# Start-up handshake of the routed-expert tail: semaphores for the initial slot ids and the cleared residual buffer

A Trainium2 kernel in raw Bass, reviewed for correctness before it was run.

## The reference

~~~python
import numpy as np
import jax
import jax.numpy as jnp
def _softmax(x, axis=-1):
    return jax.nn.softmax(x, axis=axis)
def _gelu(x):
    return jax.nn.gelu(x, approximate=True)
def _silu(x):
    return jax.nn.silu(x)
def _sigmoid(x):
    return jax.nn.sigmoid(x)
def _layernorm(x, axis=-1, eps=1e-05):
    m = jnp.mean(x, axis=axis, keepdims=True)
    v = jnp.var(x, axis=axis, keepdims=True)
    return (x - m) / jnp.sqrt(v + eps)
def _scatter_add(tgt, idx, src, axis=0):
    return tgt.at[idx].add(src)
def _segment_sum(src, seg, n):
    return jax.ops.segment_sum(src, seg, n)
kernel_name = 'mk_flamingo_gated_d1_seqx_r4_858551'
def setup_inputs(seed: int=0):
    np.random.seed(seed)
    _w = jnp.asarray
    def _rec_inputs():
        import jax
        import jax.numpy as jnp
        _rk = jax.random.key(seed)
        x = 0.0002417 + 0.9998 * jax.random.normal(jax.random.fold_in(_rk, 1), (4, 512, 256), jnp.float32)
        _lenS = 512 - jax.random.randint(jax.random.fold_in(_rk, 7), (4,), 0, max(1, 512 // 4) + 1, jnp.int32)
        _lenS2 = 512 - jax.random.randint(jax.random.fold_in(_rk, 8), (4,), 0, max(1, 512 // 4) + 1, jnp.int32)
        _ctx_1024P = jax.random.normal(jax.random.fold_in(_rk, 11), (4, 16, 256), jnp.float32)
        _ctx_1024c = jax.random.dirichlet(jax.random.fold_in(_rk, 511), 0.3 * jnp.ones((16,), jnp.float32), (4, 512))
        _ctx_1024t = jnp.einsum('bsk,bkd->bsd', _ctx_1024c, _ctx_1024P)
        _ctx_1024t = _ctx_1024t * jax.lax.rsqrt(jnp.mean(jnp.square(_ctx_1024t)) + 1e-12) * 0.953939
        ctx_1024 = 7.22013e-05 + 1.00017 * (_ctx_1024t + 0.3 * jax.random.normal(jax.random.fold_in(_rk, 611), (4, 512, 256), jnp.float32))
        _validS = jnp.arange(512)[None, :] < _lenS[:, None]
        _validS2 = jnp.arange(512)[None, :] < _lenS2[:, None]
        _causal = jnp.tril(jnp.ones((512, 512), dtype=bool))
        mask_Bx1x1xS2_if0 = jnp.where(jnp.ones((4, 1, 1, 512), dtype=bool), 0, 1).astype(jnp.int32)
        _g = jax.random.normal(jax.random.fold_in(_rk, 9001), (2, 1), jnp.float32)
        _g = jnp.sign(_g) * jnp.maximum(jnp.abs(_g), 1.0) + (_g == 0) * 1.0
        g_xattn = _g[0]
        g_ffn = _g[1]
        return (x, ctx_1024, mask_Bx1x1xS2_if0, g_xattn, g_ffn)
    x, ctx_1024, mask_Bx1x1xS2_if0, g_xattn, g_ffn = _rec_inputs()
    def _L0_xattn_setup():
        import jax, jax.numpy as jnp
        import numpy as np
        B, S, D_MODEL, H = (4, 512, 256, 16)
        DEPTH = D_MODEL // H
        def _split_heads(x):
            Bc = x.shape[0]
            return x.reshape(Bc, -1, H, DEPTH).transpose(0, 2, 1, 3)
        key = jax.random.key(seed)
        ks = jax.random.split(key, 12)
        inp = {'v': jax.random.normal(ks[0], (B, S, D_MODEL), jnp.float32), 'k': jax.random.normal(ks[1], (B, S, D_MODEL), jnp.float32), 'q': jax.random.normal(ks[2], (B, S, D_MODEL), jnp.float32), 'mask': jnp.zeros((B, 1, 1, S), jnp.int32), 'wq': jax.random.normal(ks[3], (D_MODEL, D_MODEL), jnp.float32) / np.sqrt(D_MODEL), 'bq': jnp.zeros((D_MODEL,), jnp.float32), 'wk': jax.random.normal(ks[4], (D_MODEL, D_MODEL), jnp.float32) / np.sqrt(D_MODEL), 'bk': jnp.zeros((D_MODEL,), jnp.float32), 'wv': jax.random.normal(ks[5], (D_MODEL, D_MODEL), jnp.float32) / np.sqrt(D_MODEL), 'bv': jnp.zeros((D_MODEL,), jnp.float32), 'gqw': 0.1 * jax.random.normal(ks[6], (S, 1), jnp.float32), 'gkw': 0.1 * jax.random.normal(ks[7], (S, 1), jnp.float32), 'wo': jax.random.normal(ks[8], (D_MODEL, D_MODEL), jnp.float32) / np.sqrt(D_MODEL), 'bo': jnp.zeros((D_MODEL,), jnp.float32)}
        return inp
    _L0_xattn_all = _L0_xattn_setup()
    _L0_xattn_in = {k: v for k, v in _L0_xattn_all.items() if k in ('wq', 'bq', 'wk', 'bk', 'wv', 'bv', 'gqw', 'gkw', 'wo', 'bo')}
    del _L0_xattn_all
    def _L0_ffn_setup():
        import jax, jax.numpy as jnp
        import numpy as np
        D_MODEL = 256
        N_HEAD = 16
        HEAD_DIM = D_MODEL // N_HEAD
        D_FF = 1024
        N_EXPERTS = 4
        EPS = 1e-05
        def _layer_norm(x, gamma, beta):
            mu = jnp.mean(x, axis=-1, keepdims=True)
            var = jnp.mean((x - mu) ** 2, axis=-1, keepdims=True)
            return (x - mu) / jnp.sqrt(var + EPS) * gamma + beta
        key = jax.random.key(seed)
        ks = jax.random.split(key, 20)
        f32 = jnp.float32
        sc = 1.0 / np.sqrt(D_MODEL)
        scf = 1.0 / np.sqrt(D_FF)
        return {'src': jax.random.normal(ks[0], (4, 128, D_MODEL), f32), 'Wq': jax.random.normal(ks[1], (D_MODEL, D_MODEL), f32) * sc, 'bq': jnp.zeros((D_MODEL,), f32), 'Wk': jax.random.normal(ks[2], (D_MODEL, D_MODEL), f32) * sc, 'bk': jnp.zeros((D_MODEL,), f32), 'Wv': jax.random.normal(ks[3], (D_MODEL, D_MODEL), f32) * sc, 'bv': jnp.zeros((D_MODEL,), f32), 'Wo': jax.random.normal(ks[4], (D_MODEL, D_MODEL), f32) * sc, 'bo': jnp.zeros((D_MODEL,), f32), 'router_w': jax.random.normal(ks[5], (D_MODEL, 1), f32) * 0.05, 'router_b': jnp.zeros((1,), f32), 'W1': jax.random.normal(ks[6], (N_EXPERTS, D_MODEL, D_FF), f32) * sc, 'b1': jnp.zeros((N_EXPERTS, D_FF), f32), 'W2': jax.random.normal(ks[7], (N_EXPERTS, D_FF, D_MODEL), f32) * scf, 'b2': jnp.zeros((N_EXPERTS, D_MODEL), f32), 'ln1_g': jnp.ones((D_MODEL,), f32), 'ln1_b': jnp.zeros((D_MODEL,), f32), 'ln2_g': jnp.ones((D_MODEL,), f32), 'ln2_b': jnp.zeros((D_MODEL,), f32)}
    _L0_ffn_all = _L0_ffn_setup()
    _L0_ffn_in = {k: v for k, v in _L0_ffn_all.items() if k in ('Wq', 'bq', 'Wk', 'bk', 'Wv', 'bv', 'Wo', 'bo', 'router_w', 'router_b', 'W1', 'b1', 'W2', 'b2', 'ln1_g', 'ln1_b', 'ln2_g', 'ln2_b')}
    del _L0_ffn_all
    return {'x': x, 'ctx_1024': ctx_1024, 'mask_Bx1x1xS2_if0': mask_Bx1x1xS2_if0, 'g_xattn': g_xattn, 'g_ffn': g_ffn, 'L0_xattn_wq': _L0_xattn_in['wq'], 'L0_xattn_bq': _L0_xattn_in['bq'], 'L0_xattn_wk': _L0_xattn_in['wk'], 'L0_xattn_bk': _L0_xattn_in['bk'], 'L0_xattn_wv': _L0_xattn_in['wv'], 'L0_xattn_bv': _L0_xattn_in['bv'], 'L0_xattn_gqw': _L0_xattn_in['gqw'], 'L0_xattn_gkw': _L0_xattn_in['gkw'], 'L0_xattn_wo': _L0_xattn_in['wo'], 'L0_xattn_bo': _L0_xattn_in['bo'], 'L0_ffn_Wq': _L0_ffn_in['Wq'], 'L0_ffn_bq': _L0_ffn_in['bq'], 'L0_ffn_Wk': _L0_ffn_in['Wk'], 'L0_ffn_bk': _L0_ffn_in['bk'], 'L0_ffn_Wv': _L0_ffn_in['Wv'], 'L0_ffn_bv': _L0_ffn_in['bv'], 'L0_ffn_Wo': _L0_ffn_in['Wo'], 'L0_ffn_bo': _L0_ffn_in['bo'], 'L0_ffn_router_w': _L0_ffn_in['router_w'], 'L0_ffn_router_b': _L0_ffn_in['router_b'], 'L0_ffn_W1': _L0_ffn_in['W1'], 'L0_ffn_b1': _L0_ffn_in['b1'], 'L0_ffn_W2': _L0_ffn_in['W2'], 'L0_ffn_b2': _L0_ffn_in['b2'], 'L0_ffn_ln1_g': _L0_ffn_in['ln1_g'], 'L0_ffn_ln1_b': _L0_ffn_in['ln1_b'], 'L0_ffn_ln2_g': _L0_ffn_in['ln2_g'], 'L0_ffn_ln2_b': _L0_ffn_in['ln2_b']}
def reference(x, ctx_1024, mask_Bx1x1xS2_if0, g_xattn, g_ffn, L0_xattn_wq, L0_xattn_bq, L0_xattn_wk, L0_xattn_bk, L0_xattn_wv, L0_xattn_bv, L0_xattn_gqw, L0_xattn_gkw, L0_xattn_wo, L0_xattn_bo, L0_ffn_Wq, L0_ffn_bq, L0_ffn_Wk, L0_ffn_bk, L0_ffn_Wv, L0_ffn_bv, L0_ffn_Wo, L0_ffn_bo, L0_ffn_router_w, L0_ffn_router_b, L0_ffn_W1, L0_ffn_b1, L0_ffn_W2, L0_ffn_b2, L0_ffn_ln1_g, L0_ffn_ln1_b, L0_ffn_ln2_g, L0_ffn_ln2_b):
    import jax
    import jax.numpy as jnp
    def _L0_xattn_ref(v, k, q, mask, wq, bq, wk, bk, wv, bv, gqw, gkw, wo, bo):
        import jax, jax.numpy as jnp
        import numpy as np
        B, S, D_MODEL, H = (4, 512, 256, 16)
        DEPTH = D_MODEL // H
        def _split_heads(x):
            Bc = x.shape[0]
            return x.reshape(Bc, -1, H, DEPTH).transpose(0, 2, 1, 3)
        qh = _split_heads(q @ wq + bq)
        kh = _split_heads(k @ wk + bk)
        vh = _split_heads(v @ wv + bv)
        qh = qh * gqw
        gq = jnp.sum(qh, axis=2, keepdims=True)
        kh = kh * gq * gkw
        gk = jnp.sum(kh, axis=2, keepdims=True)
        out = vh * gk + qh
        out = out.transpose(0, 2, 1, 3).reshape(out.shape[0], -1, D_MODEL)
        return out @ wo + bo
    def _L0_ffn_ref(src, Wq, bq, Wk, bk, Wv, bv, Wo, bo, router_w, router_b, W1, b1, W2, b2, ln1_g, ln1_b, ln2_g, ln2_b):
        import jax, jax.numpy as jnp
        import numpy as np
        D_MODEL = 256
        N_HEAD = 16
        HEAD_DIM = D_MODEL // N_HEAD
        D_FF = 1024
        N_EXPERTS = 4
        EPS = 1e-05
        def _layer_norm(x, gamma, beta):
            mu = jnp.mean(x, axis=-1, keepdims=True)
            var = jnp.mean((x - mu) ** 2, axis=-1, keepdims=True)
            return (x - mu) / jnp.sqrt(var + EPS) * gamma + beta
        B, T, _ = src.shape
        q = (src @ Wq + bq).reshape(B, T, N_HEAD, HEAD_DIM)
        k = (src @ Wk + bk).reshape(B, T, N_HEAD, HEAD_DIM)
        v = (src @ Wv + bv).reshape(B, T, N_HEAD, HEAD_DIM)
        scale = HEAD_DIM ** (-0.5)
        scores = jnp.einsum('bqhd,bkhd->bhqk', q, k) * scale
        probs = jax.nn.softmax(scores, axis=-1)
        attn = jnp.einsum('bhqk,bkhd->bqhd', probs, v).reshape(B, T, D_MODEL)
        attn = attn @ Wo + bo
        x = _layer_norm(src + attn, ln1_g, ln1_b)
        keys = (x @ router_w + router_b)[..., 0]
        expert_idx = jnp.remainder(jnp.floor(keys).astype(jnp.int32), N_EXPERTS)
        ff_out = jnp.zeros_like(x)
        for e in range(N_EXPERTS):
            h = jax.nn.relu(x @ W1[e] + b1[e])
            y = h @ W2[e] + b2[e]
            ff_out = ff_out + jnp.where((expert_idx == e)[..., None], y, 0.0)
        return _layer_norm(x + ff_out, ln2_g, ln2_b)
    x = x + jnp.tanh(g_xattn[0]) * _L0_xattn_ref(ctx_1024, ctx_1024, _layernorm(x, axis=-1), mask_Bx1x1xS2_if0, L0_xattn_wq, L0_xattn_bq, L0_xattn_wk, L0_xattn_bk, L0_xattn_wv, L0_xattn_bv, L0_xattn_gqw, L0_xattn_gkw, L0_xattn_wo, L0_xattn_bo)
    x = x + jnp.tanh(g_ffn[0]) * _L0_ffn_ref(_layernorm(x, axis=-1), L0_ffn_Wq, L0_ffn_bq, L0_ffn_Wk, L0_ffn_bk, L0_ffn_Wv, L0_ffn_bv, L0_ffn_Wo, L0_ffn_bo, L0_ffn_router_w, L0_ffn_router_b, L0_ffn_W1, L0_ffn_b1, L0_ffn_W2, L0_ffn_b2, L0_ffn_ln1_g, L0_ffn_ln1_b, L0_ffn_ln2_g, L0_ffn_ln2_b)
    return x
_drawn_inputs = setup_inputs
def setup_inputs(seed=0):
    import zlib
    import numpy as np
    out = dict(_drawn_inputs(seed))
    spreads = {'L0_xattn_bq': (0.0, 0.646),
     'L0_xattn_bk': (0.0, 0.1),
     'L0_xattn_bv': (0.0, 0.1),
     'L0_xattn_bo': (0.0, 0.1),
     'L0_ffn_bq': (0.0, 0.367),
     'L0_ffn_bk': (0.0, 2.0),
     'L0_ffn_bv': (0.0, 0.1),
     'L0_ffn_bo': (0.0, 0.1),
     'L0_ffn_b1': (0.0, 0.493),
     'L0_ffn_b2': (0.0, 0.35),
     'L0_ffn_ln1_g': (1.0, 0.2),
     'L0_ffn_ln1_b': (0.0, 0.1),
     'L0_ffn_ln2_g': (1.0, 0.2),
     'L0_ffn_ln2_b': (0.0, 0.27)}
    factors = {}
    for name, (base, spread) in spreads.items():
        noise = np.random.default_rng([zlib.crc32(name.encode()), seed]).standard_normal(out[name].shape)
        drawn = base * np.exp(spread * noise) if base else spread * noise
        out[name] = jnp.asarray(drawn.astype(out[name].dtype))
    for name, factor in factors.items():
        out[name] = (out[name] * factor).astype(out[name].dtype)
    return out
~~~

## The kernel before

This version failed with a semaphore race:

~~~text
SemaphoreRace: Pool (I-825) waits for semaphore $207 x0_ready >= 1, which can be met by Pool (I-805) (incremented it to 1) and also by DVE (I-3505) (incremented it to 2): on hardware the wait may pass after either.
~~~

Parts that the change does not touch are left out, as marked.

~~~python
import numpy as np
import concourse.bass as bass
from concourse import mybir
from contextlib import ExitStack
fp32 = mybir.dt.float32
fp32r = mybir.dt.float32r
int32 = mybir.dt.int32
uint32 = mybir.dt.uint32
ALU = mybir.AluOpType
ACT = mybir.ActivationFunctionType
AX = mybir.AxisListType
def gated_block_kernel(nc, x, ctx, g_xattn, g_ffn, wq, bq, wk, bk, wv, bv, gqw, gkw, wo, bo,
                       Wq, Bq, Wk, Bk, Wv, Bv, Wo, Bo, router_w, router_b, W1, b1, W2, b2,
                       ln1_g, ln1_b, ln2_g, ln2_b, out):
    B, S, D = x.shape
    H = 16
    DH = D // H
    E, _, F = W1.shape
    P = 128
    TT = S // P
    KD = D // P
    NT = B * TT
    NTOK = B * S
    NF = F // P
    EPS = 1e-5
    SCALE = DH ** -0.5
    G = 4
    HG = H // G
    SLOT = 256
    SA = SLOT // P
    MAXS = NTOK // SLOT + E - 1
    COLS = (MAXS + 1) * SA
    PAD = 2 * NTOK
    qk_dram = nc.dram_tensor("qk_dram", (4, 2, P, S), fp32, kind="Internal").ap()
    m_dram = nc.dram_tensor("m_dram", (2, 32, 4, 32), fp32, kind="Internal").ap()
    x1_dram = nc.dram_tensor("x1_dram", (NTOK, D), fp32, kind="Internal").ap()
    res_dram = nc.dram_tensor("res_dram", (NTOK, D), fp32, kind="Internal").ap()
    xf_dram = nc.dram_tensor("xf_dram", (NTOK, D), fp32, kind="Internal").ap()
    es = ExitStack()
    with es:
        def sb(name, shape, dt=fp32):
            return es.enter_context(nc.sbuf_tensor(name, shape, dt))
        def psum(name, shape):
            return es.enter_context(nc.psum_tensor(name, shape, fp32))
        def sem(name):
            return es.enter_context(nc.semaphore(name))
# ... lines 47 to 83 left out
        with ExitStack() as attention:
            def att(name, shape, dt=fp32):
                return attention.enter_context(nc.sbuf_tensor(name, shape, dt))
# ... lines 87 to 95 left out
            HL = att("HL", [P, 4, 2, S], fp32r)
            QS = att("QS", [P, H // 2, S], fp32r)
            KS = att("KS", [P, H // 2, S], fp32r)
# ... lines 99 to 122 left out
        token_id = sb("token_id", [P, NT])
        slot_x = sb("slot_x", [P, SA, D])
        slot_z = sb("slot_z", [P, SA, D])
        slot_xb = sb("slot_xb", [P, SA, D])
        slot_x1 = sb("slot_x1", [P, SA, D])
        hi_hot = sb("hi_hot", [P, 2, NT, COLS], fp32r)
        hi_f = sb("hi_f", [P, NT])
        ids, load_ids = sb("ids", [P, COLS], int32), sb("load_ids", [P, COLS], int32)
        ids_now, load_now, load_next_ids = sb("ids_now", [P, SA], int32), sb("load_now", [P, SA], int32), sb("load_next_ids", [P, SA], int32)
        r_int, r_int2 = sb("r_int", [P, NT], int32), sb("r_int2", [P, NT], int32)
        r_f = sb("r_f", [P, NT])
        onehot, upto, place = sb("onehot", [P, E, NT]), sb("upto", [P, E, NT]), sb("place", [P, E, NT])
        n_over = sb("n_over", [P, E, NTOK // SLOT])
        n_slots, ends, base = sb("n_slots", [P, E]), sb("ends", [P, E]), sb("base", [P, E])
        ends_i = sb("ends_i", [P, E], int32)
        pos_f = sb("pos_f", [P, NT])
        pos_i, lo_i = sb("pos_i", [P, NT], int32), sb("lo_i", [P, NT], int32)
        out_rows = out.rearrange("b s d -> (b s) d")
        amax = [psum(f"amax{i}", [P, 512]) for i in range(3)]
        sc, side = [[psum(f"{n}{i}", [P, 512]) for i in range(2)] for n in ("sc", "side")]
        pv = psum("pv", [P, 512])
        SEMS = {}
        def sems(names):
            return [SEMS.setdefault(n, sem(n)) for n in names.split()]
        x_loaded, c_loaded, w_loaded, W_loaded, gates_loaded = sems("x_loaded c_loaded w_loaded W_loaded gates_loaded")
        pool_ready, stack_ready, v1_ready, consts_ready, gates_ready = sems("pool_ready stack_ready v1_ready consts_ready gates_ready")
        bn_done, ve_done = sems("bn_done ve_done")
        mv_done, rstd_done = sems("mv_done0 mv_done1 mv_done2"), sems("rstd_done0 rstd_done1 rstd_done2")
        rg_done, xg_done, csum_done, g4_done, gk_done, t1_done, o_done, xb_done, x1_done, src_done, res_done = sems(
            "rg_done xg_done csum_done g4_done gk_done t1_done o_done xb_done x1_done src_done res_done")
        xT_full, cT_full, gv_full, Q_full, V_full, Y_full, sT_full, qk_full, v_full, O_full, A_full = sems(
            "xT_full cT_full gv_full Q_full V_full Y_full sT_full qk_full v_full O_full A_full")
        xT_done, cT_done, sT_done, hi_done, lo_done, v_done, max_done, mneg_done, mT_done = sems(
            "xT_done cT_done sT_done hi_done lo_done v_done max_done mneg_done mT_done")
        m_stored, x1_stored, res_stored, xf_stored, r_loaded = sems("m_stored x1_stored res_stored xf_stored r_loaded")
        m_loaded, qk_stored, stack_loaded = sems("m_loaded0 m_loaded1"), sems("qk_stored0 qk_stored1 qk_stored2 qk_stored3"), sems("stack0 stack1 stack2 stack3")
        sc_full, exp_done, pv_done, av_done, rec_done, an_done, aT_done = sems("sc_full exp_done pv_done av_done rec_done an_done aT_done")
        r_done, dot_done, xn_done, xfm_done, xf_done, keys_ready = sems("r_done dot_done xn_done xfm_done xf_done keys_ready")
        w2_loaded, route_step, onehot_done, counts_full, ends_ready, tok_id = sems(
            "w2_loaded route_step onehot_done counts_full ends_ready tok_id")
        slot_x_loaded, slot_x1_loaded, slot_ids, slot_free, xb_ready, slot_out, out_stored, slot_T, slot_xh, slot_xT_done = sems(
            "slot_x_loaded slot_x1_loaded slot_ids slot_free xb_ready slot_out out_stored slot_T slot_xh slot_xT_done")
        hot_done, ids_full, ids_ready = sems("hot_done ids_full ids_ready")
        hid_full, hid_done, hid_split, slot_mv, slot_ve, slot_rstd, z_step, y_full, y_free, w_high, w_split_dve, x0_ready, w_early, xg1_done, x1b_done, early_split, xf_last = sems(
            "hid_full hid_done hid_split slot_mv slot_ve slot_rstd z_step y_full y_free w_high w_split_dve x0_ready w_early xg1_done x1b_done early_split xf_last")
        av_v = av[:, :].rearrange("p (n d) -> p n d", d=32)
        pool_passed, dve_passed = sems("pool_passed dve_passed")
        W_LOADS, W_LOADS2 = 2 + 5 + 8 + 1 + 4, 3 + 16
        CONSTS = 12
        POOL_CONSTS = 6
        EARLY_LOADS, W2_LOADS = KD + 2 * 2, (E - 1) * KD + 2 * (E - 2) + 2
        TOK_CONSTS = 6
        def pair_of(g, hh):
            return 2 * g + hh // 2, hh % 2
        def maximum_of(m):
            return m // 16, m // 8 % 2, m // 2 % 4, 1 - m % 2
        def rows_of(c, n):
            return slice(64 * c, 64 * c + n)
        UNITS = 16 * G
        AHEAD = 24
        PV_AFTER = 5
        BLOCKS = {-92: ("cT", 0, 0), -90: ("cT", 1, 0), -89: ("xT", 0, 0), -88: ("xT", 1, 0), -82: ("gv", 0, 0),
                  -81: ("Q", 0, 0), -80: ("Q", 0, 1), -78: ("V", 0, 0), -77: ("V", 0, 1), -76: ("Q", 1, 0), -74: ("Q", 1, 1), -73: ("V", 1, 0), -72: ("V", 1, 1),
                  -68: ("Y", 0, 0), -66: ("Y", 0, 1), -65: ("Y", 1, 0), -64: ("Y", 1, 1), -50: ("sT", 0, 0), -49: ("sT", 1, 0),
                  -46: ("q", 0, 0), -45: ("q", 0, 1), -44: ("q", 1, 0), -42: ("q", 1, 1), -41: ("k", 0, 0), -40: ("k", 0, 1), -38: ("k", 1, 0), -37: ("k", 1, 1),
                  -36: ("v", 0, 0), -34: ("v", 0, 1), -33: ("v", 1, 0), -32: ("v", 1, 1), 72: ("O", 0, 0), 74: ("O", 0, 1), 75: ("O", 1, 0), 76: ("O", 1, 1)}
        EVICT = {-91: ("cT", 0), -89: ("cT", 1), -88: ("xT", 0), -87: ("xT", 1), -49: ("sT", 0), -48: ("sT", 1),
                 -44: ("q", 0), -41: ("q", 1), -39: ("k", 0), -36: ("k", 1)}
        VECTOR = {-103: (("x", 0),), -101: (("x", 1),), -100: (("x", 2),), -98: (("x", 3), ("x", TT)),
                  -93: (("scale", 0),), -92: (("scale", 1),), -91: (("scale", 2), ("scale", 3)), -88: (("cT", 0),), -86: (("cT", 1),), -81: (("gv", 0),),
                  -79: (("Q", 0),), -76: (("V", 0),), -73: (("Q", 1),), -71: (("V", 1),), -65: (("Y", 0),), -64: (("x1", 0),), -62: (("x1", 1),),
                  -63: (("Y", 1),), -61: (("x1", 2),), -60: (("x1", 3), ("x1", TT)), -56: (("src", 0), ("src", 1)), -54: (("src", 2), ("src", 3)),
                  -43: (("q", 0),), -40: (("q", 1),), -38: (("k", 0),), -35: (("k", 1),), -33: (("v", 0),), -31: (("v", 1),),
                  75: (("O", 0),), 76: (("r", 0),), 77: (("O", 1),), 78: (("r", 1),), 79: (("r", 2),), 80: (("r", 3), ("r", TT)),
                  81: (("dot", 0),), 83: (("dot", 1),), 86: (("dot", 2),), 96: (("dot", 3),), 111: (("xn", 0), ("xn", 1)), 113: (("xn", 2), ("xn", 3))}
        VECTOR.update({16 * g + 18 + i: ((part, g),) for g in range(G) for i, part in ((0, "av"), (1, "rec")) + (((4, "aT"),) if g % 2 else ())})
        QUEUE = {-117: ("load", 0), -42: ("store", 0), -39: ("store", 1), -37: ("store", 2), -34: ("store", 3),
                 -31: ("stack", 0), -22: ("stack", 1), -10: ("stack", 2), 2: ("stack", 3)}
        QUEUE.update({16 * g - 8: ("maxima", g) for g in range(G)})
        GPSIMD = {-98: "ln0", -90: "bias", -59: "ln1", -53: "x1", -47: "residual", 80: "ln2", 113: "xf"}
        GPSIMD.update({16 * g + 20: ("an", g) for g in range(G)})
        FIRST_LAYERS = {14 + 14 * i: i for i in range(E * KD)}
        EARLY = [(w, part) for w in (0, 1, 3) for part in range(2)]
        SPLITS = {202 + 4 * i: i for i in range(2 * 3)}
        SECOND_LAYERS = {144 + 10 * i: i for i in range(2 * E)}
        BEGIN = -54
        END = B * UNITS
        OVER = 7
        FIRST_PART = [("cT", 0), ("cT", 1), ("xT", 0), ("xT", 1), ("gv", 0), ("Q", 0), ("V", 0), ("Q", 1), ("V", 1), ("Y", 0), ("Y", 1)]
        LEAD = FIRST_PART + [("sT", 0), ("sT", 1), ("q", 0), ("q", 1), ("k", 0), ("k", 1), ("v", 0), ("v", 1)]
# ... lines 213 to 225 left out
        def sp_program(sp):
# ... lines 227 to 291 left out
            def load_first(e, k):
                sp.dma_start(W1_sb[:, e * KD + k, :], W1[e, k * P:(k + 1) * P, :]).then_inc(w_early if e < 1 else w2_loaded, 16)
            def load_second(e, half):
                if e == 0 and half == 0:
# ... lines 296 to 300 left out
                n = NF // 2
                sp.dma_start(W2_sb[e][:, half * n:(half + 1) * n, :], W2[e, half * n * P:(half + 1) * n * P, :].rearrange("(k p) d -> p k d", p=P)).then_inc(w_early if e < 2 else w2_loaded, 16)
            for u in range(BEGIN, END):
                for b, (what, i) in at(QUEUE, u):
# ... lines 305 to 317 left out
            sp.wait_ge(xf_done, B * TT)
            sp.dma_start(xf_dram[(B - 1) * S:B * S, :].rearrange("(t p) d -> p t d", p=P), t_r[:, :, :]).then_inc(xf_last, 16)
        def pool_program(pool):
            nc.gpsimd.memset(ident[:, :], 0.0).then_inc(pool_ready, 1)
            nc.gpsimd.memset(mhalf[:, :], -0.5).then_inc(pool_ready, 1)
            pool.wait_ge(pool_ready, 2)
            nc.gpsimd.affine_select(out=ident[:, :], in_=ident[:, :], compare_op=ALU.not_equal, fill=1.0,
                                    base=0, pattern=[[-1, P]], channel_multiplier=1).then_inc(pool_ready, 1)
            steps = [0]
            def rsqrt(b, l):
                steps[0] += 1
                pool.wait_ge(mv_done[l], b * TT + TT)
                nc.gpsimd.tensor_scalar(var_eps[:, :], mv[l][:, :, 1], EPS, None, ALU.add).then_inc(ve_done, 1)
                pool.wait_ge(ve_done, steps[0])
                nc.gpsimd.tensor_tensor(rstd[l][:, :], var_eps[:, :], mhalf[:, :], ALU.pow).then_inc(rstd_done[l], 1)
                pool.wait_ge(rstd_done[l], b + 1)
            def token_rows(dram, b):
                return dram[b * S:(b + 1) * S, :].rearrange("(t p) d -> p t d", p=P)
            def scale(b):
                rsqrt(b, 0)
                nc.gpsimd.tensor_tensor(rg[:, :], rstd[0][:, :], gqw_col[:, :], ALU.mult).then_inc(rg_done, 1)
            def bias(b):
                pool.wait_ge(xg_done, b * TT + TT)
                if b == 0:
                    pool.wait_ge(consts_ready, CONSTS)
                for t in range(TT):
                    nc.gpsimd.tensor_tensor(xin[:, t, :], xin[:, t, :], rows_bc[:, BO, :], ALU.add).then_inc(xb_done, 1)
            def src_scale(b):
                rsqrt(b, 1)
            def store_x1(b):
                for t in range(TT):
                    pool.wait_ge(src_done, b * TT + t + 1)
                    nc.gpsimd.tensor_tensor(xin[:, t, :], xin[:, t, :], rows_bc[:, B2, :], ALU.add).then_inc(x1b_done, 1)
                pool.wait_ge(x1b_done, b * TT + TT)
                pool.dma_start(token_rows(x1_dram, b), xin[:, :, :]).then_inc(x1_stored, 16)
            def residual(b):
                pool.wait_ge(sT_full, b * 2 + 2)
                for t in range(TT):
                    nc.gpsimd.tensor_tensor(t_a[:, t, :], t_a[:, t, :], rows_bc[:, BO2, :], ALU.add).then_inc(res_done, 1)
                pool.wait_ge(res_done, b * TT + TT)
                pool.dma_start(token_rows(res_dram, b), t_a[:, :, :]).then_inc(res_stored, 16)
# ... lines 359 to 363 left out
            def ffn_scale(b):
                rsqrt(b, 2)
                nc.gpsimd.tensor_copy(rstds[:, b * TT:(b + 1) * TT], rstd[2][:, :]).then_inc(keys_ready, 1)
            def ffn_input(b):
                for t in range(TT):
                    pool.wait_ge(xn_done, b * TT + t + 1)
                    nc.gpsimd.tensor_tensor(t_r[:, t, :], t_r[:, t, :], rows_bc[:, G1, :], ALU.mult).then_inc(xfm_done, 1)
                for t in range(TT):
                    pool.wait_ge(xfm_done, b * TT + t + 1)
                    nc.gpsimd.tensor_tensor(t_r[:, t, :], t_r[:, t, :], rows_bc[:, B1, :], ALU.add).then_inc(xf_done, 1)
                pool.wait_ge(xf_done, b * TT + TT)
                pool.dma_start(token_rows(xf_dram, b), t_r[:, :, :]).then_inc(xf_stored, 16)
                if b < B - 1:
                    pool.wait_ge(xf_stored, b * 16 + 16)
                    load_residual(b + 1)
            nc.gpsimd.memset(KS[:, :, :].bitcast(fp32), 1.0).then_inc(stack_ready, 1)
            pool.wait_ge(stack_ready, 1)
            pool.wait_ge(gates_loaded, 48)
# ... lines 382 to 387 left out
            def split_early(w, part):
                n = (KD, NF)[w % 2] // 2
                whole, high, low = [t[:, part * n:(part + 1) * n, :] for t in expert_weights(w)]
                if (w, part) == EARLY[0][:2]:
                    pool.wait_ge(w_early, EARLY_LOADS * 16)
                    pool.wait_ge(pv_done, (B - 1) * 16)
                    for j in range(4):
                        pool.wait_ge(qk_stored[j], B * 16)
                nc.gpsimd.tensor_copy(high, whole).then_inc(early_split, 1)
                pool.wait_ge(early_split, 2 * EARLY.index((w, part)) + 1)
                nc.gpsimd.tensor_tensor(low, whole, high.bitcast(fp32), ALU.subtract).then_inc(early_split, 1)
            def routing_constants():
                pool.wait_ge(sc_full, END)
                for t, pattern, base_id, per_row in ((thresholds, [[SLOT, NTOK // SLOT]], 0, 0), (lo_is, [[1, P]], 0, 0),
                                                     (hi_is, [[P, COLS]], 0, 0), (token_id, [[P, NT]], -PAD, 1), (expert_id, [[1, E]], 0, 0)):
                    nc.gpsimd.iota(t[:, :], pattern, base=base_id, channel_multiplier=per_row, allow_small_or_imprecise_dtypes=True).then_inc(tok_id, 1)
                nc.gpsimd.memset(ones[:, :], 1.0).then_inc(pool_ready, 1)
                nc.gpsimd.memset(before[:, :], 0.0).then_inc(pool_ready, 1)
                nc.gpsimd.memset(not_first[:, :, :], 1.0).then_inc(pool_ready, 1)
                pool.wait_ge(pool_ready, POOL_CONSTS)
                nc.gpsimd.memset(not_first[:, :, 0], 0.0).then_inc(pool_ready, 1)
                nc.gpsimd.affine_select(out=before[:, :], in_=before[:, :], compare_op=ALU.is_gt, fill=-1.0,
                                        base=0, pattern=[[1, P]], channel_multiplier=-1).then_inc(tok_id, 1)
            def normalised(b, g):
                pool.wait_ge(rec_done, b * G + g + 1)
                wait(pool, aT_done, b * 2 + g // 2)
                nc.gpsimd.tensor_tensor(an[:, :, g % 2, :], av_v[:, :, 0:DH], rec[:, :].unsqueeze(2).broadcast_to([P, S // 32, DH]), ALU.mult).then_inc(an_done, 1)
            for u in range(BEGIN, END + OVER):
                for b, what in at(GPSIMD, u):
# ... lines 417 to 470 left out
        def dve_program(dve):
# ... lines 472 to 622 left out
            for u in range(BEGIN, END + OVER):
                if 0 <= u + AHEAD < END:
                    row_maximum(u + AHEAD)
                for b, tasks in at(VECTOR, u):
                    for task, i in tasks:
                        side_work(task, i, b)
            split_weights(dve, nc.vector, w_split_dve, (2,))
            side_work("O", 0, B - 1)
            side_work("r", 0, B - 1)
# ... lines 632 to 723 left out
                for half in range(1 if task in ("cT", "xT", "gv", "sT") else 2):
                    side_work(task, i, half, 0)
            pe.wait_ge(stack_ready, 1)
            pe.wait_ge(v1_ready, 2)
            for u in range(BEGIN, END + OVER):
                if u % 2 == 0:
                    for c in range(2):
                        if 0 <= u + c < END:
                            score(u + c)
                        if 0 <= u + c + AHEAD < END:
                            score_for_maxima(u + c + AHEAD)
                r = u - PV_AFTER
                if r % 4 == 0 and 0 <= r < END:
                    weighted_values(r // 4)
                for b, (task, i, half) in at(BLOCKS, u):
                    side_work(task, i, half, b)
            for i in range(2):
                for half in range(2):
                    side_work("O", i, half, B - 1)
            tail_pe(pe)
        hid_bank = [bank[:, 0:SLOT] for bank in (sc[0], sc[1], amax[2], side[1])]
        PARTS = ((0, 0), (1, 0), (0, 1))
        def expert_weights(w):
            e = w // 2
            if w % 2 == 0:
                return [W1_sb[:, e * KD:(e + 1) * KD, :], W1_hi[e][:, :, :], W1_lo[:, e * KD:(e + 1) * KD, :]]
            return [W2_sb[e][:, :, :], W2_hi[e][:, :, :], W2_lo[:, e * NF:(e + 1) * NF, :]]
        def expert_slots(eng):
            first = 0
            for e in range(E):
                end = eng.value_load(ends_i[0:1, e:e + 1], min_val=e + 1, max_val=MAXS - (E - 1 - e))
                yield e, first, end
                first = end
        LATE = (2, 4, 5, 6, 7)
        def split_weights(eng, ops, done, which):
            for w in which:
                whole, high, low = expert_weights(w)
                eng.wait_ge(w_high, LATE.index(w) + 1)
                ops.tensor_tensor(low, whole, high.bitcast(fp32), ALU.subtract).then_inc(done, 1)
        def tail_pool(pool):
            def load_rows(to, dram, at, s):
                for a in range(SA):
                    nc.gpsimd.indirect_dma_start(to[:, a, :], None, dram, bass.IndirectOffsetOnAxis(ap=at[:, a:a + 1], axis=0)).then_inc(s, 16)
            nc.gpsimd.iota(ids_now[:, :], [[0, SA]], base=PAD, channel_multiplier=0).then_inc(x0_ready, 1)
            pool.wait_ge(x1_stored, B * 16)
            pool.wait_ge(xf_stored, (B - 1) * 16)
            pool.wait_ge(xf_last, 16)
            pool.wait_ge(ids_ready, 2)
            load_rows(slot_x, xf_dram, load_ids, slot_x_loaded)
            load_rows(slot_x1, x1_dram, load_ids, slot_x1_loaded)
            pool.sem_inc(slot_free, 1)
            pool.wait_ge(x0_ready, 1)
            def finish(n):
                pool.wait_ge(slot_ve, n + 1)
                pool.sem_inc(pool_passed, 1)
                nc.gpsimd.tensor_tensor(rstd[0][:, 0:SA], var_eps[:, 0:SA], mhalf[:, 0:SA], ALU.pow).then_inc(slot_rstd, 1)
            def send(n):
                pool.wait_ge(slot_out, n * SA + SA)
                pool.sem_inc(pool_passed, 1)
                for a in range(SA):
                    nc.gpsimd.indirect_dma_start(out_rows, bass.IndirectOffsetOnAxis(ap=ids_now[:, a:a + 1], axis=0), slot_z[:, a, :], None,
                                                 bounds_check=NTOK - 1, oob_is_err=False).then_inc(out_stored, 16)
            def sent(n):
                pool.wait_ge(out_stored, (n + 1) * 16 * SA)
                pool.sem_inc(slot_free, 1)
            for e, first, end in expert_slots(pool):
                with pool.Fori(first, end) as i:
                    nc.gpsimd.tensor_copy(load_next_ids[:, :], load_ids[:, bass.ds(i * SA + SA, SA)]).then_inc(slot_ids, 1)
                    pool.wait_ge(slot_ids, i * 3 + 1)
                    pool.sem_inc(pool_passed, 1)
                    pool.wait_ge(xb_ready, i + 2)
                    pool.sem_inc(pool_passed, 1)
                    pool.wait_ge(slot_T, i + 1)
                    pool.sem_inc(pool_passed, 1)
                    load_rows(slot_x, xf_dram, load_next_ids, slot_x_loaded)
                    finish(i)
                    nc.gpsimd.tensor_copy(load_now[:, :], load_ids[:, bass.ds(i * SA, SA)]).then_inc(slot_ids, 1)
                    pool.wait_ge(slot_ids, i * 3 + 2)
                    pool.sem_inc(pool_passed, 1)
                    send(i)
                    load_rows(slot_x1, x1_dram, load_now, slot_x1_loaded)
                    sent(i)
                    nc.gpsimd.tensor_copy(ids_now[:, :], ids[:, bass.ds(i * SA, SA)]).then_inc(slot_ids, 1)
                    pool.wait_ge(slot_ids, i * 3 + 3)
                    pool.sem_inc(pool_passed, 1)
            finish(end)
            send(end)
            sent(end)
        def tail_act(act):
            act.wait_ge(w2_loaded, W2_LOADS * 16)
            act.wait_ge(pv_done, B * 16)
            for w in LATE:
                whole, high, low = expert_weights(w)
                nc.scalar.activation(high, whole, ACT.Identity).then_inc(w_high, 1)
            act.wait_ge(res_stored, B * 16)
            act.wait_ge(ends_ready, 1)
            act.sem_inc(hid_done, 4)
            def x_high(n):
                act.wait_ge(slot_T, n + 1)
                nc.scalar.activation(slot_xT[:, 0, :, :].rearrange("p k n -> p (k n)"), side[0][:, :], ACT.Identity).then_inc(slot_xh, 1)
            x_high(0)
            for e, first, end in expert_slots(act):
                with act.Fori(first, end) as i:
                    for f in range(NF):
                        q = f // 2
                        act.wait_ge(hid_full, i * NF + f + 1)
                        act.wait_ge(hid_split, i * (NF // 2) + q + 1)
                        bias = b1_col[:, e * NF + f:e * NF + f + 1]
                        nc.scalar.activation(hid[:, q % 2, f % 2, :], hid_bank[f % 4], ACT.Relu, bias=bias)
                        nc.scalar.activation(hid_hi[:, f, :], hid_bank[f % 4], ACT.Relu, bias=bias).then_inc(hid_done, 1)
                    x_high(i + 1)
        def tail_dve(dve):
# ... lines 836 to 853 left out
            for t in range(TT):
                nc.vector.scalar_tensor_tensor(t_r[:, t, :], t_r[:, t, :], mv[2][:, t, 0:1], rows_bc[:, G1, :], ALU.subtract, ALU.mult).then_inc(xg1_done, 1)
            dve.wait_ge(counts_full, 1)
            count = pv[:, E * NT:2 * E * NT].rearrange("p (e t) -> p e t", e=E)
# ... lines 858 to 864 left out
            step[0] += 1
            link(nc.vector.tensor_tensor(base[:, :], ends[:, :], n_slots[:, :], ALU.subtract))
            link(nc.vector.scalar_tensor_tensor(place[:, :, :], base[:, :].unsqueeze(2).broadcast_to([P, E, NT]), float(SLOT), place[:, :, :], ALU.mult, ALU.add))
            link(nc.vector.tensor_tensor(place[:, :, :], place[:, :, :], onehot[:, :, :], ALU.mult))
            link(nc.vector.reduce_sum(pos_f[:, :], place[:, :, :].rearrange("p e t -> p t e"), AX.X))
# ... lines 870 to 878 left out
            dve.wait_ge(rstd_done[2], B)
            dve.wait_ge(xg1_done, TT)
            for t in range(TT):
                nc.vector.scalar_tensor_tensor(t_r[:, t, :], t_r[:, t, :], rstd[2][:, t:t + 1], rows_bc[:, B1, :], ALU.mult, ALU.add).then_inc(xf_done, 1)
                if t > 0:
                    low_hot(4 * t)
            dve.wait_ge(ids_full, 1)
            nc.vector.tensor_scalar(load_ids[:, :], pv[:, 0:COLS], float(PAD), float(NTOK - 1), ALU.add, ALU.min).then_inc(ids_ready, 1)
            nc.vector.tensor_scalar(ids[:, :], pv[:, 0:COLS], float(PAD), None, ALU.add).then_inc(ids_ready, 1)
            nc.vector.memset(slot_xb[:, :, :], 0.0).then_inc(x0_ready, 1)
            split_weights(dve, nc.vector, w_split_dve, (4, 5, 6, 7))
            dve.wait_ge(w2_loaded, W2_LOADS * 16)
            dve.sem_inc(hid_split, 2)
            def x_low(n):
                dve.wait_ge(slot_xh, n + 1)
                nc.vector.tensor_tensor(slot_xT[:, 1, :, :].rearrange("p k n -> p (k n)"), side[0][:, :], slot_xT[:, 0, :, :].bitcast(fp32).rearrange("p k n -> p (k n)"), ALU.subtract).then_inc(slot_xT_done, 1)
            def split_hidden(i, q):
                dve.wait_ge(hid_done, i * NF + 2 * q + 2 + 4)
                high, low = [h[:, 2 * q:2 * q + 2, :] for h in (hid_hi, hid_lo)]
                nc.vector.tensor_tensor(low, hid[:, q % 2, :, :], high.bitcast(fp32), ALU.subtract).then_inc(hid_split, 1)
            def residual(n):
                dve.wait_ge(xb_ready, n + 1)
                dve.wait_ge(slot_free, n + 1)
                dve.wait_ge(y_full, n + 1)
                nc.vector.tensor_tensor(slot_z[:, 0, :], amax[0][:, 0:D], slot_xb[:, 0, :], ALU.add).then_inc(z_step, 1)
                nc.vector.tensor_tensor(slot_z[:, 1, :], amax[1][:, 0:D], slot_xb[:, 1, :], ALU.add).then_inc(y_free, 1)
                dve.wait_ge(y_free, n + 1)
                dve.sem_inc(z_step, 1)
            def add_bias(e, n):
                dve.wait_ge(slot_x_loaded, (n + 1) * 16 * SA)
                nc.vector.tensor_tensor(slot_xb[:, :, :], slot_x[:, :, :], b2_bc[:, e:e + 1, :].broadcast_to([P, SA, D]), ALU.add).then_inc(xb_ready, 1)
            def slot_stats(n):
                for a in range(SA):
                    dve.wait_ge(z_step, n * 8 + 2)
                    nc.vector.bn_stats(stats[:, a, :], slot_z[:, a, :]).then_inc(z_step, 1)
                dve.wait_ge(z_step, n * 8 + 4)
                dve.sem_inc(dve_passed, 1)
                for a in range(SA):
                    nc.vector.bn_aggr(mv[0][:, a, :], stats[:, a, :]).then_inc(slot_mv, 1)
                dve.wait_ge(slot_mv, n * SA + SA)
                nc.vector.tensor_scalar(var_eps[:, 0:SA], mv[0][:, 0:SA, 1], EPS, None, ALU.add).then_inc(slot_ve, 1)
            def layernorm(n):
                dve.wait_ge(slot_rstd, n + 1)
                for a in range(SA):
                    nc.vector.tensor_scalar(slot_z[:, a, :], slot_z[:, a, :], mv[0][:, a, 0:1], rstd[0][:, a:a + 1], ALU.subtract, ALU.mult).then_inc(z_step, 1)
                for a in range(SA):
                    dve.wait_ge(z_step, n * 8 + 5 + a)
                    nc.vector.tensor_tensor(slot_z[:, a, :], slot_z[:, a, :], rows_bc[:, G2, :], ALU.mult).then_inc(z_step, 1)
                dve.wait_ge(slot_x1_loaded, (n + 1) * 16 * SA)
                for a in range(SA):
                    dve.wait_ge(z_step, n * 8 + 7 + a)
                    nc.vector.tensor_tensor(slot_z[:, a, :], slot_z[:, a, :], slot_x1[:, a, :], ALU.add).then_inc(slot_out, 1)
            x_low(0)
            dve.wait_ge(x0_ready, 2)
            dve.sem_inc(xb_ready, 1)
            for e, first, end in expert_slots(dve):
                with dve.Fori(first, end) as i:
                    residual(i)
                    add_bias(e, i)
                    split_hidden(i, 0)
                    slot_stats(i)
                    split_hidden(i, 1)
                    layernorm(i)
                    split_hidden(i, 2)
                    split_hidden(i, 3)
                    x_low(i + 1)
            residual(end)
            slot_stats(end)
            layernorm(end)
        def tail_pe(pe):
            pe.wait_ge(tok_id, TOK_CONSTS)
            pe.wait_ge(onehot_done, 1)
            oh = onehot[:, :, :].rearrange("p e t -> p (e t)")
            nc.tensor.matmul(pv[:, 0:E * NT], before[:, :], oh, start=True, stop=True)
            nc.tensor.matmul(pv[:, E * NT:2 * E * NT], ones[:, :], oh, start=True, stop=True).then_inc(counts_full, 1)
            for t in range(NT):
                if t % 4 == 0:
                    pe.wait_ge(hot_done, (3, 4, 5, 6)[t // 4])
                last = nc.tensor.matmul(pv[:, 0:COLS], lo_hot[:, t, :], hi_hot[:, 1, t, :], start=(t == 0), stop=(t == NT - 1))
            last.then_inc(ids_full, 1)
            pe.wait_ge(w2_loaded, W2_LOADS * 16)
            pe.wait_ge(ends_ready, 1)
            pe.sem_inc(y_full, 1)
            def transpose_x(n):
                pe.wait_ge(slot_x_loaded, (n + 1) * 16 * SA)
                for k in range(KD):
                    for a in range(SA):
                        last = nc.tensor.transpose(side[0][:, k * SLOT + a * P:k * SLOT + (a + 1) * P], slot_x[:, a, k * P:(k + 1) * P], ident[:, :])
                last.then_inc(slot_T, 1)
            def up(e, i, f):
                pe.wait_ge(hid_done, i * NF + f + 1)
                steps = [(k, part) for k in range(KD) for part in PARTS]
                for k, (xp, wp) in steps:
                    w = (W1_hi[e][:, k, f * P:(f + 1) * P], W1_lo[:, e * KD + k, f * P:(f + 1) * P])[wp]
                    last = nc.tensor.matmul(hid_bank[f % 4], w, slot_xT[:, xp, k, :], start=((k, (xp, wp)) == steps[0]), stop=((k, (xp, wp)) == steps[-1]))
                last.then_inc(hid_full, 1)
            def down(e, i, f):
                pe.wait_ge(hid_split, i * (NF // 2) + f // 2 + 3)
                if f == 0:
                    pe.wait_ge(y_free, i + 1)
                for a in range(SA):
                    for xp, wp in PARTS:
                        w = (W2_hi[e][:, f, :], W2_lo[:, e * NF + f, :])[wp]
                        last = nc.tensor.matmul(amax[a][:, 0:D], (hid_hi, hid_lo)[xp][:, f, a * P:(a + 1) * P], w, start=(f == 0 and (xp, wp) == PARTS[0]), stop=(f == NF - 1 and (xp, wp) == PARTS[-1]))
                if f == NF - 1:
                    last.then_inc(y_full, 1)
            transpose_x(0)
            for e, first, end in expert_slots(pe):
                wait(pe, early_split, 2 * len(EARLY))
                wait(pe, w_split_dve, (0, 1, 3, 5)[e])
                with pe.Fori(first, end) as i:
                    pe.wait_ge(slot_xT_done, i + 1)
# ... lines 991 to 997 left out
            pe.wait_ge(slot_free, end + 2)
            pe.wait_ge(slot_x_loaded, (end + 1) * 16 * SA)
        block = es.enter_context(nc.Block())
        @block.sync
        def _(sp):
            sp_program(sp)
        @block.gpsimd
        def _(pool):
            pool_program(pool)
# ... lines 1007 to 1015 left out
_INS = ["x", "ctx_1024", "g_xattn", "g_ffn",
# ... lines 1017 to 1021 left out
def kernel(**inputs):
# ... lines 1023 to 1026 left out
    for name in _INS:
        a = np.ascontiguousarray(inputs[name])
        arrays[f"in_{name}"] = a
        args.append(nc.dram_tensor(f"in_{name}", a.shape, mybir.dt.from_np(a.dtype), kind="ExternalInput").ap())
    out = nc.dram_tensor("out_dram", (4, 512, 256), fp32, kind="ExternalOutput").ap()
# ... lines 1032 to 1035 left out
~~~

## The change

The routed-expert tail starts its slot pipeline with two prepared buffers: `ids_now`, filled on Pool with an out-of-range id, and `slot_xb`, cleared on DVE. Each buffer now has its own semaphore. Pool signals and awaits `ids0_ready` for the ids, and DVE signals and awaits `x0_ready` for the cleared buffer. Every wait then has exactly one increment that can meet it.

~~~diff
--- before.py
+++ after.py
@@ -162,10 +162,10 @@
             "w2_loaded route_step onehot_done counts_full ends_ready tok_id")
         slot_x_loaded, slot_x1_loaded, slot_ids, slot_free, xb_ready, slot_out, out_stored, slot_T, slot_xh, slot_xT_done = sems(
             "slot_x_loaded slot_x1_loaded slot_ids slot_free xb_ready slot_out out_stored slot_T slot_xh slot_xT_done")
         hot_done, ids_full, ids_ready = sems("hot_done ids_full ids_ready")
-        hid_full, hid_done, hid_split, slot_mv, slot_ve, slot_rstd, z_step, y_full, y_free, w_high, w_split_dve, x0_ready, w_early, xg1_done, x1b_done, early_split, xf_last = sems(
-            "hid_full hid_done hid_split slot_mv slot_ve slot_rstd z_step y_full y_free w_high w_split_dve x0_ready w_early xg1_done x1b_done early_split xf_last")
+        hid_full, hid_done, hid_split, slot_mv, slot_ve, slot_rstd, z_step, y_full, y_free, w_high, w_split_dve, x0_ready, w_early, xg1_done, x1b_done, early_split, xf_last, ids0_ready = sems(
+            "hid_full hid_done hid_split slot_mv slot_ve slot_rstd z_step y_full y_free w_high w_split_dve x0_ready w_early xg1_done x1b_done early_split xf_last ids0_ready")
         av_v = av[:, :].rearrange("p (n d) -> p n d", d=32)
         pool_passed, dve_passed = sems("pool_passed dve_passed")
         W_LOADS, W_LOADS2 = 2 + 5 + 8 + 1 + 4, 3 + 16
         CONSTS = 12
@@ -763,17 +763,17 @@
         def tail_pool(pool):
             def load_rows(to, dram, at, s):
                 for a in range(SA):
                     nc.gpsimd.indirect_dma_start(to[:, a, :], None, dram, bass.IndirectOffsetOnAxis(ap=at[:, a:a + 1], axis=0)).then_inc(s, 16)
-            nc.gpsimd.iota(ids_now[:, :], [[0, SA]], base=PAD, channel_multiplier=0).then_inc(x0_ready, 1)
+            nc.gpsimd.iota(ids_now[:, :], [[0, SA]], base=PAD, channel_multiplier=0).then_inc(ids0_ready, 1)
             pool.wait_ge(x1_stored, B * 16)
             pool.wait_ge(xf_stored, (B - 1) * 16)
             pool.wait_ge(xf_last, 16)
             pool.wait_ge(ids_ready, 2)
             load_rows(slot_x, xf_dram, load_ids, slot_x_loaded)
             load_rows(slot_x1, x1_dram, load_ids, slot_x1_loaded)
             pool.sem_inc(slot_free, 1)
-            pool.wait_ge(x0_ready, 1)
+            pool.wait_ge(ids0_ready, 1)
             def finish(n):
                 pool.wait_ge(slot_ve, n + 1)
                 pool.sem_inc(pool_passed, 1)
                 nc.gpsimd.tensor_tensor(rstd[0][:, 0:SA], var_eps[:, 0:SA], mhalf[:, 0:SA], ALU.pow).then_inc(slot_rstd, 1)
@@ -928,9 +928,9 @@
                 for a in range(SA):
                     dve.wait_ge(z_step, n * 8 + 7 + a)
                     nc.vector.tensor_tensor(slot_z[:, a, :], slot_z[:, a, :], slot_x1[:, a, :], ALU.add).then_inc(slot_out, 1)
             x_low(0)
-            dve.wait_ge(x0_ready, 2)
+            dve.wait_ge(x0_ready, 1)
             dve.sem_inc(xb_ready, 1)
             for e, first, end in expert_slots(dve):
                 with dve.Fori(first, end) as i:
                     residual(i)
~~~

## The check

The check is the build for the chip, then a run in the instruction-level simulator with its race detector on. The run must end, and the outputs must be finite and agree with the reference within bounds. The ways it can end:

A. it passes
B. a data race: two accesses to the same memory (SBUF, PSUM or DRAM) that nothing orders, a PSUM bank conflict among them
C. a semaphore race: a wait that different increments can meet, or an increment or clear that is not ordered with a wait and can change what the wait sees
D. deadlock or hang: instructions wait on each other for ever, whether the build finds the cycle, the simulator stops, or the run times out
E. NaN or inf turns up in an output or on the way
F. wrong values: finite, but they differ from the reference by more than the check allows
G. a read of memory that was never written or still holds another tile's data, or an access out of bounds
H. the build refuses the kernel: no space, an operand or instruction that the hardware rules do not allow, or a check of the builder such as low-precision accumulation
I. the chip stops the program with an error

## The review, before the run

**The reported race.** Previously Pool's iota and DVE's memset both raised `x0_ready`, and nothing ordered the two, so Pool's wait for 1 could be met by either.
- `ids0_ready` now has one visible increment (`iota(ids_now...)`) and one wait (`pool.wait_ge(ids0_ready, 1)`), both on Pool.
- `x0_ready` has one visible increment (`memset(slot_xb...)`) and one wait (`dve.wait_ge(x0_ready, 1)`), both on DVE.
- The old report showed `x0_ready` raised to 1 by Pool and to 2 by DVE, which fits there being only those two increments. The threshold fell from 2 to 1 along with the count, so the wait cannot starve.

**Lost ordering.** DVE's old wait for 2 also followed the iota. DVE never touches `ids_now`; only Pool's iota, Pool's copies and Pool's indirect stores do. The first `send(0)` comes after the `ids0_ready` wait. `residual(0)` still follows Pool through `slot_free >= 1`.

**Semaphore budget.** Counting the names puts `x0_ready` 108th, at $207. The list now ends about nine later, near $216, which is well below 256.

**Slot-loop counts** (`i` runs over all experts; end is at most 11):
- `xb_ready`: 1 from `sem_inc`, then `add_bias(i)` makes it i+2. `residual(i)` needs i+1 and Pool needs i+2.
- `slot_free`: 1 at the start, and `sent(n)` makes it n+2. `residual(n)` needs n+1; PE's last wait is end+2, met by `sent(end)`.
- `z_step`: 2 in `residual`, 2 from `bn_stats`, 2 from the subtract and multiply, 2 from the gain. That is 8 per slot, matching `n * 8 + ...`.
- `hid_split`: starts at 2, so `split_hidden(i, q)` makes it 4i+q+3, which is what `down` waits for.
- `hid_done`: starts at 4. `up` at i*8+f+1 therefore means ACT has finished with the bank's user four steps back.
- `w_split_dve`: 1, 3, 5 for experts 1 to 3, with `w=2` split early and 4 to 7 in the tail.
- `w2_loaded`: 6 + 4 + 2 = 12. `w_early`: 2 + 4 = 6.
- `slot_x_loaded`: 32 per slot. Both DMAs are needed for each threshold, and the next pair follows `xb_ready` and `slot_T`.

**Buffer reuse.**
- `slot_xb`: memset, then the `x0_ready` wait, then `residual(0)`. `residual` waits on `y_free` before `add_bias` overwrites it.
- `slot_z`: rewritten only after `out_stored` reaches the full count, through `slot_free`.
- `slot_x1`: reloaded after `slot_out`, so after DVE's last read.
- `ids_now`: rewritten after `sent(i)`, when the stores reading it have finished.
- `rstd[0]` and `var_eps`: alternate between Pool and DVE through `slot_ve` and `slot_rstd`.
- `side[0]`: the next transpose follows `slot_xT_done`, so ACT and DVE have both read it.
- `amax[0]` and `amax[1]`: `down` at f == 0 waits `y_free >= i + 1`.

**Semaphores with two producers.** `xf_done` is still raised by Pool for batches 0 to 2 and by DVE for the last. DVE waits `rstd_done[2] >= B` first. Pool should signal that after its "xf" step at 241, because "ln2" for batch 3 falls at 272, past the main loop's end at 263. That orders the producers. The remaining visible compute semaphores in the tail have a single producer.

**Uninitialised data and bounds.** The first slot output combines old, written `amax` data with zeros. It is sent to id 4096, which `bounds_check=NTOK - 1` drops. The `load_ids` slice starts at most at MAXS*SA and fits COLS = (MAXS+1)*SA.

**Numerics.** The arithmetic is unchanged.

**Least trust.** The slot loop and late weight splits deserve the least trust. They run at or after the point where the earlier version stopped, the seven PE lines that interleave `up` and `down` are not shown, and the tail buffers may reuse attention memory. The visible waits close each hazard examined. The DVE memset follows `ids_full`, which PE raises after its attention matmuls.

Chances: A 76%, B 6%, C 7%, D 3%, E 1%, F 4%, G 1%, H 1%, I 1%.

Forecast: A

## The result

The version failed with a data race.

~~~text
RaceCondition: Single-core race (core 0)
WRITE(load_now) without proper synchronization with prior op READ(load_now) that updates slot_x1_loaded to 48, but this WRITE only waited on slot_x1_loaded >= 32.
Prior Instruction I-889 :  PL DMACopy out=[dt.float32@slot_x1_set:[[512, 128], [1, 256]]] in=[dt.float32@x1_dram_set:[[256, 2048], [1, 256]], dt.int32@load_now_set:[[2, 128], [1, 1]], R[Pool_last_index_887]] queue=qPoolDynamic mode=Copy oob_is_err=True cce_op=AluOpType.bypass single_packet=False ant_dge_precooked=False  update:S[slot_x1_loaded]+=16
Current Instruction I-870 :  PL TensorCopy out=[dt.int32@load_now_set:[[2, 128], [1, 2]]] in=[dt.int32@load_ids_set:R[Pool_tmp_873][[24, 128], [1, 2]]]  update:S[slot_ids]++1
~~~

## The repair

A later version passed the same check. Against the failing version:

~~~diff
--- before.py
+++ after.py
@@ -791,18 +791,20 @@
                     nc.gpsimd.tensor_copy(load_next_ids[:, :], load_ids[:, bass.ds(i * SA + SA, SA)]).then_inc(slot_ids, 1)
                     pool.wait_ge(slot_ids, i * 3 + 1)
                     pool.sem_inc(pool_passed, 1)
                     pool.wait_ge(xb_ready, i + 2)
                     pool.sem_inc(pool_passed, 1)
                     pool.wait_ge(slot_T, i + 1)
                     pool.sem_inc(pool_passed, 1)
                     load_rows(slot_x, xf_dram, load_next_ids, slot_x_loaded)
                     finish(i)
+                    pool.wait_ge(slot_x1_loaded, i * (16 * SA) + 16 * SA)
+                    pool.sem_inc(pool_passed, 1)
                     nc.gpsimd.tensor_copy(load_now[:, :], load_ids[:, bass.ds(i * SA, SA)]).then_inc(slot_ids, 1)
                     pool.wait_ge(slot_ids, i * 3 + 2)
                     pool.sem_inc(pool_passed, 1)
                     send(i)
                     load_rows(slot_x1, x1_dram, load_now, slot_x1_loaded)
                     sent(i)
                     nc.gpsimd.tensor_copy(ids_now[:, :], ids[:, bass.ds(i * SA, SA)]).then_inc(slot_ids, 1)
                     pool.wait_ge(slot_ids, i * 3 + 3)
                     pool.sem_inc(pool_passed, 1)
~~~

## Why

**The fault.** The unordered pair is in Pool's slot loop, on the offset tile `load_now`. The writer is `nc.gpsimd.tensor_copy(load_now[:, :], load_ids[:, bass.ds(i * SA, SA)])`. The readers are the two indirect DMAs of `load_rows(slot_x1, x1_dram, load_now, slot_x1_loaded)`, which take `load_now` as their row offsets. The next trip overwrites the tile, and before that Pool waits on nothing that shows those DMAs have finished.

**The counts.** Before the loop, `load_rows(slot_x1, x1_dram, load_ids, slot_x1_loaded)` issues SA = 2 DMAs of 16, so `slot_x1_loaded` reaches 32. In trip i = 0 the first DMA that reads `load_now` raises it to 48 and the second to 64. The 48 in the message is therefore the first of these DMAs in trip 0. The next write to `load_now` is in trip 1.

**What Pool knows at that write.**
- `send(0)` waited `slot_out` for 2. DVE raises `slot_out` in `layernorm(0)`, after `dve.wait_ge(slot_x1_loaded, (n + 1) * 16 * SA)`, which is 32. This gives the ">= 32" of the message.
- `sent(0)` waits `out_stored`, which counts the output stores. It says nothing about the loads issued after them.
- Trip 1 waits `xb_ready >= 3`, which DVE raises in `add_bias(1)`, before `slot_stats(1)`. It also waits `slot_T >= 2`, which PE raises.
- `finish(1)` waits `slot_ve >= 2`. DVE raises that in `slot_stats(1)`.
- DVE's wait for 64 stands in `layernorm(1)`, after `slot_stats(1)`. It also follows `dve.wait_ge(slot_rstd, n + 1)`, which Pool itself supplies in `finish(1)`.

Nothing therefore orders the wait for 64 before Pool's copy. Pool learns of it only in `send(1)`, one step too late. The visible PE and ACT code never waits on `slot_x1_loaded`. I-870 and I-889 fit one loop body met again over its back edge, with the copy placed before the DMA in the code.

**What the change under review did.** The split of `x0_ready` and `ids0_ready` does not touch `load_now`. The semaphore race reported before is not the first failure any more, and this fault, whose lines were already present, became the first failure.

**The repair.** The line that cures it is `pool.wait_ge(slot_x1_loaded, i * (16 * SA) + 16 * SA)`, placed before the copy. When trip i reaches it, 32 have been issued before the loop and 32 in each earlier trip, which makes 32(i + 1), exactly the threshold. Every earlier reader of `load_now` has then completed. In trip 0 the initial loads meet it. It cannot block for ever on Pool's own later work, since all those DMAs were issued earlier. This is real ordering, not a silenced check, and the version with it passed.

The companion `pool.sem_inc(pool_passed, 1)` orders nothing between `load_now` and the DMAs. It follows the pattern of the loop's other waits, and the evidence does not show what it is for.

Moving the copy behind the `slot_out` wait in `send` should order the two as well, because that wait follows DVE's wait for the full count (not run).

**Not settled.** `load_next_ids` is reused in the same way, and Pool has no visible direct wait on `slot_x_loaded`. The repaired version passed with those lines unchanged.

## On a chip

Possibly: if an indirect DMA still needed its offsets when trip i + 1 rewrote `load_now`, wrong rows of `x1_dram` would land in `slot_x1` and be added to the output. The code provides no wait against this, and the Trainium skill's page "DMA: Bandwidth & Descriptors" accepts only the full completion count as proof that a DMA has landed. Nothing shown says when the offsets are fetched, and much slot work lies between the two, so how often it would do harm is open.

## The review in hindsight

The step that went wrong is the list under "Buffer reuse". It says "`ids_now`: rewritten after `sent(i)`, when the stores reading it have finished" and "`slot_x1`: reloaded after `slot_out`, so after DVE's last read". For `slot_x1` the review followed the destination of the load, but not the offset tile that the same DMA reads. `load_now` and `load_next_ids` are absent from the list, although both are rewritten every trip and read by DMAs. The summary "The visible waits close each hazard examined" was true only because this hazard was never examined.

The question already asked for `ids_now` would have found it: which wait shows that the DMAs reading the tile are done? For `ids_now` there is `pool.wait_ge(out_stored, ...)` in `sent`. For `load_now` the counter is `slot_x1_loaded`, and no visible Pool line waits on it. The only visible waiter is DVE in `layernorm`, after `slot_stats`, while Pool's copy follows `finish(i)`, whose `slot_ve` DVE raises in `slot_stats`, and the trip's earlier waits do not follow that `layernorm` either as far as the code is shown. Writing 32 against 64 for trip 1 would have shown the gap from visible code.

The review was right that the change closes the reported semaphore race, and it named the slot loop among the places of least trust. It still left B at 6%, for code lying beyond where the earlier version had stopped.

## What to carry to other kernels

Count the offset tile of an indirect DMA as read until that DMA's completion semaphore has its full count, and find the wait that covers it before the tile is rewritten in the next trip. A wait by another engine helps only if the rewriting engine has since synchronised with a point after that wait. When a change removes the first reported fault, check the code past the point of that report as if it were new.
